# A change to a kernel

A Trainium2 kernel in raw Bass. Each change is traced through the code before it is run; then its result is given, and at the end why.

## The inputs

The reference program's inputs, by name, type and shape:

~~~text
L0_attn_x: float32 [2, 512, 256]
L0_attn_W_in: float32 [1312, 256]
L0_attn_conv_w: float32 [768, 4]
L0_attn_conv_b: float32 [768]
L0_attn_dt_bias: float32 [32]
L0_attn_A_log: float32 [32]
L0_attn_D: float32 [32]
L0_attn_norm_w: float32 [512]
L0_attn_W_out: float32 [256, 512]
L0_ffn_gate_w: float32 [256, 768]
L0_ffn_up_w: float32 [256, 768]
L0_ffn_down_w: float32 [768, 256]
L0_ffn_gate_scale: float32 [768]
L0_ffn_up_scale: float32 [768]
L0_ffn_down_scale: float32 [256]
~~~

## The kernel

This version passes the check below. Parts that the changes do not touch are left out, as marked.

~~~python
from contextlib import ExitStack
import concourse.bass as bass
from concourse import mybir
ALU = mybir.AluOpType
ACT = mybir.ActivationFunctionType
F32 = mybir.dt.float32
F32R = mybir.dt.float32r
BF16 = mybir.dt.bfloat16
U32 = mybir.dt.uint32
P = 128
LC = 64
NS = 128
HP = 16
LN_EPS = 1e-5
RMS_EPS = 1e-6
DT_MIN, DT_MAX = 0.001, 0.1
EXPONENT = 0x7F800000
E4M3_MIN_NORMAL = 2.0 ** -6
ROUND_TO_E4M3 = 1.5 * 2.0 ** 20
CONV_ORDER = (4, 5, 0, 1, 2, 3)
FFN0 = range(0, 12)
FFN1 = range(12, 24)
BANKS = [
# ... lines 24 to 36 left out
def number_jobs():
    found = {}
    for k, users in enumerate(BANKS):
        before, fills = None, 0
        for job in users:
            fills += job[0] not in ("inter", "down")
            found[job] = k, before, fills
            before = job
    return found
def mamba_and_ffn_block(nc, x, w_in, conv_w, conv_b, dt_bias, a_log, d_skip, norm_w, w_out,
                        gate_w, up_w, down_w, gate_scale, up_scale, down_scale, out):
    NB, S, DIM = x.shape
    H = a_log.shape[0]
    HID = norm_w.shape[0]
    CONV = conv_w.shape[0]
    I = gate_w.shape[1]
    TAPS = conv_w.shape[1]
    NT = S // P
    NN = NB * NT
    NC = S // LC
    KT = DIM // P
    NM = HID // P
    NV = CONV // P
    NI = I // P
    NG = H // 2
    GM = NG // NM
    SH = S // 2
    NP = NI * 2 * NB
    Z_STEPS = (4, 5, 7, 9)
    BY_TANH = NP // 2 - 1
    JOB = number_jobs()
    with ExitStack() as ctx:
        def sb(name, shape, dt=F32):
            return ctx.enter_context(nc.sbuf_tensor(name, shape, dt))
        def sem(name):
            return ctx.enter_context(nc.semaphore(name))
        bank = [ctx.enter_context(nc.psum_tensor(f"bank{i}", [P, 512], F32)) for i in range(8)]
        cs_dram = nc.dram_tensor("cs_scratch", [NB, H, S], F32).ap()
# ... lines 75 to 80 left out
        minus_half = sb("minus_half", [P, NT])
        convw = sb("convw", [P, NV, TAPS])
        convb = sb("convb", [P, NV])
        heads = sb("heads", [P, 4])
        dcol = sb("dcol", [P, NM])
# ... lines 86 to 106 left out
        xn_lo = sb("xn_lo", [P, NB, KT, S], F32R)
        xbc = sb("xbc", [P, NB, NV, S])
        sz = sb("sz", [P, NB, NM, S])
        dtA = sb("dtA", [P, S])
# ... lines 111 to 185 left out
        def wait_filled(eng, name, n=0):
            k, _, fills = JOB[name, n]
            eng.wait_ge(full[k], fills)
            return bank[k]
        def bank_of(name, n=0):
            return bank[JOB[name, n][0]]
        def states_before(c):
            return c - c // NC
        def wait_states_made(eng, n):
            c = 2 * n + 1 if (2 * n + 1) % NC != NC - 1 else 2 * n
            eng.wait_ge(state_ready, states_before(c) + 1)
        def by_head(ap, shape):
            return ap.unsqueeze(2).broadcast_to(shape)
        def read_out(name, n):
            kind, _, i = name.rpartition("_")
            i = int(i) if i.isdigit() else 0
            return {
# ... lines 203 to 205 left out
                "dt": lambda: (dt_exp, n + 1),
                "conv": lambda: (conv_done, n * NV + CONV_ORDER.index(i) + 1),
                "dtok": lambda: (dtok_step, 3 * n + 2),
                "cs": lambda: (cs_s_ready, 4 * n + 4),
# ... lines 210 to 224 left out
            def load_x(h):
                b, half = divmod(h, 2)
                sp.dma_start(x_sb[:, 2 * h:2 * h + 2, :],
                             x[b, half * SH:(half + 1) * SH, :].rearrange("(t p) k -> p t k", p=P)).then_inc(x_in[h], 16)
# ... lines 229 to 250 left out
            def store_cs(b):
                sp.wait_ge(csT_ready, b + 1)
                sp.dma_start(cs_dram[b], csT[:, :]).then_inc(cs_stored, 16)
# ... lines 254 to 268 left out
            def store(n):
                b, t = divmod(n, NT)
                sp.wait_ge(res_ready, n + 1)
                sp.dma_start(out[b, t * P:(t + 1) * P, :], x_sb[:, n, :]).then_inc(stored, 16)
# ... lines 273 to 284 left out
        def _(pool):
# ... lines 286 to 298 left out
            def reciprocal_std(b):
                pool.wait_ge(var_ready, b + 1)
                pool.wait_ge(half_ready, 1)
                pool.tensor_tensor(rstd[:, :], var_eps[:, :], minus_half[:, :], ALU.pow).then_inc(rstd_ready, 1)
            def round_weights(i, nat, q, arrived):
                pool.wait_ge(magic_ready, i + 1)
                pool.wait_ge(arrived, 16)
                pool.tensor_tensor(nat, nat, magic[i % 2], ALU.add).then_inc(added, 1)
                pool.wait_ge(added, i + 1)
                pool.tensor_tensor(q[:, :, :].rearrange("p k i -> p (k i)"), nat, magic[i % 2],
                                   ALU.subtract).then_inc(ffn_q_ready, 1)
            def segments(n, parts=(0, 1)):
                b, t = divmod(n, NT)
                pool.wait_ge(cs_spread[n % 3], 32 * (n // 3 + 1))
                pool.wait_ge(cs_s_ready, 4 * (b + 1))
                for part in parts:
                    gs = slice(part * NG // 2, (part + 1) * NG // 2)
                    seg = mix[:, n % 3, gs, :].rearrange("p g (e l) -> p g e l", l=LC)
                    at_s = cs_s[:, b, gs, 2 * t:2 * t + 2]
                    pool.tensor_tensor(seg, at_s.unsqueeze(3).broadcast_to([P, NG // 2, 2, LC]), seg,
                                       ALU.subtract).then_inc(seg_ready, 1)
            def decayed_x(n):
                b, t = divmod(n, NT)
                pool.wait_ge(decays_ready, 3 * (b + 1))
                pool.wait_ge(xdt_ready, n + 1)
                if n >= 2:
                    wait_states_made(pool, n - 2)
                pool.tensor_tensor(xw[:, n % 2, :].rearrange("p (h q) -> p h q", q=HP),
                                   xdt[:, n % 2, :].rearrange("p (h q) -> p h q", q=HP),
                                   by_head(decay_out[:, b, t, :], [P, H, HP]), ALU.mult).then_inc(xw_ready, 1)
            def fuse_low(k):
                pool.wait_ge(hi_ready, k + 1)
                if k >= 3:
                    pool.wait_ge(down_done, k - 2)
                pool.tensor_tensor(fuse_lo[:, k % 3, :], fuse[:, k % 3, :], fuse_hi[:, k % 3, :].bitcast(F32),
                                   ALU.subtract).then_inc(lo_ready, 1)
            def add_ffn(n):
                pool.wait_ge(ffn_out, n + 1)
                pool.tensor_tensor(x_sb[:, n, :], x_sb[:, n, :], ffn[:, n % 2, :], ALU.add).then_inc(ffn_added, 1)
            def sum_squares(n):
                pool.wait_ge(square_ready, n + 1)
                pool.tensor_tensor(sq2[:, :, :], square[:, 0:2, :], square[:, 2:4, :], ALU.add).then_inc(sq2_ready, 1)
                pool.wait_ge(sq2_ready, n + 1)
                if n:
                    wait_filled(pool, "out", n - 1)
                pool.tensor_tensor(sqsum[:, :], sq2[:, 0, :], sq2[:, 1, :], ALU.add).then_inc(sqsum_ready, 1)
            def reciprocal_rms(n):
                pool.wait_ge(ms_ready, n + 1)
                pool.tensor_tensor(rrms[:, n % 2:n % 2 + 1], ms[:, n % 2:n % 2 + 1], minus_half[:, 0:1],
                                   ALU.pow).then_inc(rrms_ready, 1)
# ... lines 349 to 354 left out
            pool.memset(btok[:, :, :, :], 0.0).then_inc(zeros_ready, 1)
            for j in range(NP // 2):
                fuse_low(j)
                if j == NI + 1:
# ... lines 359 to 365 left out
            for n in range(NN + 1):
                k = NP // 2 + 2 * n
                if n:
                    sum_squares(n - 1)
                if k < NP:
                    fuse_low(k)
                if n + 1 < NN:
                    decayed_x(n + 1)
                if k + 1 < NP:
                    fuse_low(k + 1)
                if n:
# ... lines 377 to 389 left out
        def _(pe):
            def claim(name, n=0):
                k, before, _ = JOB[name, n]
                if before:
                    pe.wait_ge(*read_out(*before))
                return bank[k]
            def fill(name, n=0):
                return full[JOB[name, n][0]]
            def turn(dst, src, n):
                return pe.transpose(dst, src, ident[0:n, 0:n])
            def turn_w_in(name, arrived, count, blocks):
                pe.wait_ge(arrived, count)
                for k in range(KT):
                    to = claim(f"{name}{k}")
                    for n, r in enumerate(blocks):
                        rows = P if r < 10 else H
                        src = w_nat[:, r, k * P:(k + 1) * P] if r < 10 else w_dt_nat[0:H, k * P:(k + 1) * P]
                        last = turn(to[:, n * P:n * P + rows], src, rows)
                    last.then_inc(fill(f"{name}{k}"), 1)
            def turn_w_out():
                pe.wait_ge(w_out_in, 16)
                for n in range(2):
                    to = claim(f"wo_{n}")
                    for i in range(2):
                        for r in range(2):
                            m = 2 * n + i
                            last = turn(to[:, i * DIM + r * P:i * DIM + (r + 1) * P],
                                        wo_nat[:, r, m * P:(m + 1) * P], P)
                    last.then_inc(fill(f"wo_{n}"), 1)
            def turn_xn(b):
                for k in range(KT):
                    to = claim(f"xn_{k}", b)
                    for t in range(NT):
                        pe.wait_ge(xn_ready, b * NT + t + 1)
                        last = turn(to[:, t * P:(t + 1) * P], xn[:, t, k * P:(k + 1) * P], P)
                    last.then_inc(fill(f"xn_{k}", b), 1)
            def in_projection(name, b, col):
                to = claim(name, b)
                ops = [(w, a, k) for w, a in ((w_hi, xn_hi), (w_lo, xn_hi), (w_hi, xn_lo)) for k in range(KT)]
                for n, (w, a, k) in enumerate(ops):
                    last = pe.matmul(to[:, :], w[:, k, col:col + P], a[:, b, k, :],
                                     start=(n == 0), stop=(n == len(ops) - 1))
                last.then_inc(fill(name, b), 1)
# ... lines 433 to 455 left out
            def turn_dt(b):
                to = claim("dtok", b)
                pe.wait_ge(da_ready, b + 1)
                for t in range(NT):
                    last = pe.transpose(to[:, t * 2 * H:(t + 1) * 2 * H], dtA[2 * H:4 * H, t * P:(t + 1) * P],
                                        ident[2 * H:4 * H, 2 * H:4 * H])
                last.then_inc(fill("dtok", b), 1)
            def gate_up(k):
                h, i = divmod(k, NI)
                b, half = divmod(h, 2)
                if k == 0:
                    pe.wait_ge(ffn_q_ready, 2)
                to = claim("gu", k)
                for at, q in ((0, gate_q), (SH, up_q)):
                    for n, (part, kt) in enumerate([(part, kt) for kt in range(KT) for part in (xn_hi, xn_lo)]):
                        last = pe.matmul(to[:, at:at + SH], q[:, kt, i * P:(i + 1) * P],
                                         part[:, b, kt, half * SH:(half + 1) * SH],
                                         start=(n == 0), stop=(n == 2 * KT - 1))
                last.then_inc(fill("gu", k), 1)
            def down(k):
                h, i = divmod(k, NI)
                to = claim("down", h) if i == 0 else bank_of("down", h)
                if k == 0:
                    pe.wait_ge(ffn_q_ready, 3)
                pe.wait_ge(lo_ready, k + 1)
                for t in range(2):
                    for part in (fuse_hi, fuse_lo):
                        last = pe.matmul(to[:, t * DIM:(t + 1) * DIM], part[:, k % 3, t * P:(t + 1) * P],
                                         down_q[:, i, :], start=(i == 0 and t == 0 and part is fuse_hi),
                                         stop=(i == NI - 1 and part is fuse_lo), skip_group_check=True)
                last.then_inc(down_done, 1)
            def turn_tokens(n):
                b, t = divmod(n, NT)
                cols = slice(t * P, (t + 1) * P)
                to = claim("xtok", n)
                for m in range(NM):
                    last = turn(to[:, m * P:(m + 1) * P], xbc[:, b, m, cols], P)
                last.then_inc(fill("xtok", n), 1)
                to = claim("btcb", n)
                turn(to[:, 0:P], xbc[:, b, 4, cols], P)
                pe.matmul(to[:, P:2 * P], xbc[:, b, 4, cols], xbc[:, b, 5, cols],
                          start=True, stop=True).then_inc(fill("btcb", n), 1)
            def chunk_state(c):
                n, e = divmod(c, 2)
                to = claim("s", c)
                if e == 0:
                    pe.wait_ge(btok_ready, 2 * n + 2)
                    pe.wait_ge(xw_ready, n + 1)
                pe.matmul(to[:, :], btok[:, n % 2, e, :], xw[:, n % 2, :], start=True,
                          stop=True).then_inc(fill("s", c), 1)
            def from_states(n):
                b, t = divmod(n, NT)
                to = claim("inter", n)
                for e in range(2):
                    if t or e:
                        c = 2 * n + e
                        pe.wait_ge(state_ready, states_before(c))
                        at = t * P + e * LC
                        pe.matmul(to[e * LC:(e + 1) * LC, :], xbc[:, b, 5, at:at + LC], state[:, c % 3, :],
                                  start=True, stop=True).then_inc(inter_done, 1)
            def within_chunks(n):
                b, t = divmod(n, NT)
                to = claim("y", n)
                if n == 0:
                    pe.wait_ge(diag_ready, NM)
                for m in range(NM):
                    pe.matmul(to[:, m * P:(m + 1) * P], diag_d[:, m, :], xbc[:, b, m, t * P:(t + 1) * P],
                              start=(m == 0), stop=False, skip_group_check=True)
                pe.wait_ge(xdiag_ready, 4 * n + 4)
                for m in range(NM):
                    if m % 2 == 0:
                        pe.wait_ge(mix_ready, 2 * n + m // 2 + 1)
                    for e in range(2):
                        for i in range(GM):
                            g = m * GM + i
                            at = m * P + e * LC
                            pe.matmul(to[32 * i:32 * (i + 1), at:at + LC],
                                      xdiag[:, n % 2, e, 32 * g:32 * (g + 1)],
                                      mix[:, n % 3, g, e * LC:(e + 1) * LC],
                                      start=False, stop=False, skip_group_check=True)
                pe.wait_ge(inter_ready, n + 1)
                for m in range(NM):
                    last = pe.matmul(to[:, m * P:(m + 1) * P], inter[:, n % 2, m * P:(m + 1) * P], ident[:, :],
                                     start=False, stop=True, skip_group_check=True)
                last.then_inc(fill("y", n), 1)
            def out_projection(n):
                b, t = divmod(n, NT)
                to = claim("out", n)
                if n == 0:
                    pe.wait_ge(wo_ready, NM)
                pe.wait_ge(y_ready, n + 1)
                for m in range(NM):
                    pe.matmul(to[:, 0:DIM], sz[:, b, m, t * P:(t + 1) * P], woT[:, m, :], start=(m == 0),
                              stop=(m == NM - 1), skip_group_check=True)
            def sum_of_squares(n):
                pe.wait_ge(sqsum_ready, n + 1)
                pe.matmul(bank_of("out", n)[:, DIM:DIM + 1], sqsum[:, :], ones[:, :], start=False, stop=True,
                          skip_group_check=True).then_inc(fill("out", n), 1)
            def convolved(n, b):
                i = CONV_ORDER[n]
                in_projection(f"conv_{i}", b, HID + i * P)
            def dt_projection(b):
                in_projection("dt", b, 2 * HID + 2 * NS + H - P)
            pe.wait_ge(ident_ready, 1)
            turn_w_in("w_b", w_b_in, 32, (8, 9, 10))
            turn_xn(0)
            turn_w_in("w_a", w_a_in, 16, range(4, 8))
            pe.wait_ge(w_lo_ready, 2)
            pe.wait_ge(xn_lo_ready, KT)
            dt_projection(0)
            convolved(0, 0)
            convolved(1, 0)
            turn_w_out()
            pe.wait_ge(w_lo_ready, 4)
            convolved(2, 0)
            turn_dt(0)
            convolved(3, 0)
            turn_w_in("w_c", w_c_in, 16, range(0, 4))
            convolved(4, 0)
            convolved(5, 0)
            pe.wait_ge(w_lo_ready, 6)
            for i in range(NM):
                in_projection(f"z_{i}", 0, i * P)
            turn_xn(1)
            gate_up(0)
            gate_up(1)
            sums_of_da(0)
            gate_up(2)
            pe.wait_ge(xn_lo_ready, 2 * KT)
            dt_projection(1)
            convolved(0, 1)
            convolved(1, 1)
            for j in range(NP // 2):
                if 1 < j < NP // 2 - 1:
                    gate_up(j + 1)
                if j + 2 < NV:
                    convolved(j + 2, 1)
                elif j in Z_STEPS:
                    in_projection(f"z_{Z_STEPS.index(j)}", 1, Z_STEPS.index(j) * P)
                if j:
                    down(j - 1)
                if j == 2:
                    turn_dt(1)
                if j == NV:
                    pe.wait_ge(silu_done, NV)
                    turn_tokens(0)
                if j == NV + 4:
                    sums_of_da(1)
                if j == NV + 5:
                    turn_tokens(1)
            for n in range(NN):
                k = NP // 2 + 2 * n
                chunk_state(2 * n)
                if n and n + 1 < NN:
                    if n + 1 == NT:
                        pe.wait_ge(silu_done, 2 * NV)
                    turn_tokens(n + 1)
                if k < NP:
                    gate_up(k)
                if n:
                    out_projection(n - 1)
                if k <= NP:
                    down(k - 1)
                if n % NT < NT - 1:
                    chunk_state(2 * n + 1)
                if k < NP:
                    gate_up(k + 1)
                if n:
                    sum_of_squares(n - 1)
                if k < NP:
                    down(k)
                from_states(n)
                within_chunks(n)
            out_projection(NN - 1)
            sum_of_squares(NN - 1)
        @block.scalar
        def _(act):
            with nc.allow_non_contiguous_dma(reason="small parameters"):
                act.dma_start(heads[3 * H:4 * H, 0:1],
                              dt_bias.rearrange("(h o) -> h o", o=1)).then_inc(front_params_in, 16)
                act.dma_start(heads[3 * H:4 * H, 1:2],
                              a_log.rearrange("(h o) -> h o", o=1)).then_inc(front_params_in, 16)
                act.dma_start(convw[:, :, :], conv_w.rearrange("(m p) k -> p m k", p=P)).then_inc(front_params_in, 16)
                act.dma_start(convb[:, :], conv_b.rearrange("(m p) -> p m", p=P)).then_inc(front_params_in, 16)
                act.dma_start(normw[:, :], norm_w.rearrange("(m p) -> p m", p=P)).then_inc(norm_w_in, 16)
            def weights_high(name, col, width):
                for k in range(KT):
                    src = wait_filled(act, f"{name}{k}")
                    act.activation(w_hi[:, k, col:col + width], src[:, 0:width], ACT.Copy).then_inc(w_hi_ready, 1)
            def xn_high(b):
                for k in range(KT):
                    src = wait_filled(act, f"xn_{k}", b)
                    act.activation(xn_hi[:, b, k, :], src[:, :], ACT.Copy).then_inc(xn_hi_ready, 1)
            def layer_norm():
                act.wait_ge(shift_ready, 1)
                wait_filled(act, "xn_1", 0)
                for t in range(NT):
                    act.activation(xn[:, t, :], x_sb[:, NT + t, :], ACT.Identity, bias=shift[:, t:t + 1],
                                   scale=rstd[:, t:t + 1]).then_inc(xn_ready, 1)
            def softplus(b, between=lambda: None):
                src = wait_filled(act, "dt", b)
                if b:
                    wait_filled(act, "dtok", b - 1)
                act.activation(dtA[3 * H:4 * H, :], src[3 * H:4 * H, :], ACT.Exp,
                               bias=heads[3 * H:4 * H, 0:1]).then_inc(dt_exp, 1)
                between()
                act.wait_ge(dt_exp, b + 1)
                act.activation(dtA[3 * H:4 * H, :], dtA[3 * H:4 * H, :], ACT.Ln, bias=1.0).then_inc(dt_ln, 1)
            def last_tap(n, b):
                i = CONV_ORDER[n]
                src = wait_filled(act, f"conv_{i}", b)
                if b and n == 0:
                    act.wait_ge(ffn_q_ready, 2)
                act.activation(xbc[:, b, i, :], src[:, :], ACT.Identity, bias=convb[:, i:i + 1],
                               scale=convw[:, i, TAPS - 1:TAPS]).then_inc(tap_done, 1)
            def w_out_normed():
                act.wait_ge(norm_w_in, 16)
                for m in range(NM):
                    src = wait_filled(act, f"wo_{m // 2}")
                    act.activation(woT[:, m, :], src[:, (m % 2) * DIM:(m % 2 + 1) * DIM], ACT.Copy,
                                   scale=normw[:, m:m + 1]).then_inc(wo_ready, 1)
            def diagonals():
                act.wait_ge(d_skip_in, 16 * NM)
                for m in range(NM):
                    act.activation(diag_d[:, m, :], ident[:, :], ACT.Copy, scale=dcol[:, m:m + 1]).then_inc(diag_ready, 1)
            def cs_by_head(b):
                src = wait_filled(act, "csT", b)
                if b:
                    act.wait_ge(cs_stored, 16 * b)
                act.activation(csT[:, :], src[0:H, :], ACT.Copy).then_inc(csT_ready, 1)
            def decays(b):
                src = wait_filled(act, "cs", b)
                act.activation(decay_in[:, b, :, :], src[:, 0:P].rearrange("p (t h) -> p t h", h=H),
                               ACT.Exp).then_inc(decays_ready, 1)
                act.activation(decay_out[:, b, :, :], src[:, P:2 * P].rearrange("p (t h) -> p t h", h=H),
                               ACT.Exp).then_inc(decays_ready, 1)
                act.activation(decay_all[:, b, :, :], src[:, 2 * P:4 * P].rearrange("p (c h) -> p c h", h=H),
                               ACT.Exp).then_inc(decays_ready, 1)
            def silu_conv(n, b):
                i = CONV_ORDER[n]
                act.wait_ge(conv_done, b * NV + n + 1)
                act.activation(xbc[:, b, i, :], xbc[:, b, i, :], ACT.Silu).then_inc(silu_done, 1)
            def silu_z(i, b):
                src = wait_filled(act, f"z_{i}", b)
                if b and i == 0:
                    act.wait_ge(ffn_q_ready, 3)
                act.activation(sz[:, b, i, :], src[:, :], ACT.Silu).then_inc(sz_ready, 1)
            def gate(k):
                i = k % NI
                src = wait_filled(act, "gu", k)
                if k >= 3:
                    act.wait_ge(lo_ready, k - 2)
                if k < BY_TANH:
                    act.activation(fuse[:, k % 3, :], src[:, 0:SH], ACT.Silu,
                                   scale=gscale[:, i:i + 1]).then_inc(gate_ready, 1)
                else:
                    if k == BY_TANH:
                        act.wait_ge(half_scales_ready, 1)
                    act.activation(fuse[:, k % 3, :], src[:, 0:SH], ACT.Tanh,
                                   scale=half_gscale[:, i:i + 1]).then_inc(gate_ready, 1)
            def fuse_high(k):
                act.wait_ge(fuse_ready, k + 1)
                if k >= 3:
                    act.wait_ge(down_done, k - 2)
                act.activation(fuse_hi[:, k % 3, :], fuse[:, k % 3, :], ACT.Copy).then_inc(hi_ready, 1)
            def b_tokens(n):
                src = wait_filled(act, "btcb", n)
                act.wait_ge(zeros_ready, 2)
                if n >= 2:
                    wait_states_made(act, n - 2)
                for e in range(2):
                    rows = slice(e * LC, (e + 1) * LC)
                    act.activation(btok[rows, n % 2, e, :], src[rows, 0:P], ACT.Copy).then_inc(btok_ready, 1)
            def spread_x(n):
                act.wait_ge(xdt_ready, n + 1)
                act.wait_ge(zeros_ready, 2)
                if n >= 2:
                    wait_filled(act, "y", n - 2)
                pick = lambda ap: ap.rearrange("p (g j q) -> p g j q", j=2, q=HP)
                for e in range(2):
                    for j in range(2):
                        act.activation(pick(xdiag[j * LC:(j + 1) * LC, n % 2, e, :])[:, :, j, :],
                                       pick(xdt[e * LC:(e + 1) * LC, n % 2, :])[:, :, j, :],
                                       ACT.Copy).then_inc(xdiag_ready, 1)
            def cap_segments(n, part):
                seg = mix[:, n % 3, part * NG // 2:(part + 1) * NG // 2, :]
                act.wait_ge(seg_ready, 2 * n + part + 1)
                act.activation(seg, seg, ACT.Relu).then_inc(seg_capped, 1)
            def exp_segments(n, part):
                seg = mix[:, n % 3, part * NG // 2:(part + 1) * NG // 2, :]
                act.wait_ge(seg_capped, 2 * n + part + 1)
                act.activation(seg, seg, ACT.Exp, scale=-1.0).then_inc(seg_exp, 1)
            def squares(n):
                b, t = divmod(n, NT)
                act.wait_ge(y_ready, n + 1)
                if n:
                    act.wait_ge(sq2_ready, n)
                act.activation(square[:, :, :], sz[:, b, :, t * P:(t + 1) * P], ACT.Square).then_inc(square_ready, 1)
            weights_high("w_b", HID + 512, 2 * P + H)
            xn_high(0)
            act.wait_ge(front_params_in, 4 * 16)
            act.activation(heads[3 * H:4 * H, 2:3], heads[3 * H:4 * H, 1:2], ACT.Exp).then_inc(a_exp, 1)
            weights_high("w_a", HID, 512)
            softplus(0)
            last_tap(0, 0)
            last_tap(1, 0)
            w_out_normed()
            last_tap(2, 0)
            last_tap(3, 0)
            weights_high("w_c", 0, 512)
            last_tap(4, 0)
            last_tap(5, 0)
            diagonals()
            silu_conv(0, 0)
            silu_conv(1, 0)
            silu_z(0, 0)
            silu_z(1, 0)
            layer_norm()
            xn_high(1)
            silu_z(2, 0)
            silu_z(3, 0)
            act.wait_ge(scales_in, 3 * 16)
            gate(0)
            gate(1)
            silu_conv(2, 0)
            silu_conv(3, 0)
            fuse_high(0)
            cs_by_head(0)
            gate(2)
            decays(0)
            softplus(1, between=lambda: last_tap(0, 1))
            last_tap(1, 1)
            for j in range(NP // 2):
                if 1 < j < NP // 2 - 1:
                    gate(j + 1)
                if j + 2 < NV:
                    last_tap(j + 2, 1)
                elif j in Z_STEPS:
                    silu_z(Z_STEPS.index(j), 1)
                if j + 1 < NP // 2:
                    fuse_high(j + 1)
                if 0 < j <= NV - NM:
                    silu_conv(NM + j - 1, 0)
                if NM <= j < NM + NV:
                    silu_conv(j - NM, 1)
                if j == NV + 1:
                    b_tokens(0)
                    spread_x(0)
                    cap_segments(0, 0)
                    cap_segments(0, 1)
            exp_segments(0, 0)
            exp_segments(0, 1)
            for n in range(NN):
                k = NP // 2 + 2 * n
                if k < NP:
                    gate(k)
                if n == 0:
                    cs_by_head(1)
                    decays(1)
                else:
                    squares(n - 1)
                if n + 1 < NN:
                    b_tokens(n + 1)
                if k < NP:
                    fuse_high(k)
                if n + 1 < NN:
                    spread_x(n + 1)
                if k < NP:
                    gate(k + 1)
                    fuse_high(k + 1)
                if n + 1 < NN:
                    for part in range(2):
                        cap_segments(n + 1, part)
                        exp_segments(n + 1, part)
            squares(NN - 1)
        @block.vector
        def _(dve):
            def masks():
                dve.wait_ge(masks_step, 5)
                dve.memset(whole[0:LC, 0, :], 1.0).then_inc(masks_ready, 1)
                dve.memset(whole[LC:P, 1, :], 1.0).then_inc(masks_ready, 1)
                dve.memset(tri[0:LC, LC:P], 0.0).then_inc(masks_ready, 1)
                dve.memset(suffix[LC:P, 0:LC], 0.0).then_inc(masks_ready, 1)
                for e in range(2):
                    dve.tensor_copy(causal[e * LC:(e + 1) * LC, :],
                                    tri[e * LC:(e + 1) * LC, e * LC:(e + 1) * LC]).then_inc(masks_ready, 1)
                dve.memset(ones[:, :], 1.0).then_inc(masks_ready, 1)
            def layer_norm_stats(b):
                for t in range(NT):
                    if t % 2 == 0:
                        dve.wait_ge(x_in[2 * b + t // 2], 16)
                    if b and t == 0:
                        dve.wait_ge(xn_ready, NT * b)
                    dve.bn_stats(stats[:, t, :], x_sb[:, b * NT + t, :]).then_inc(stats_done, 1)
                for t in range(NT):
                    dve.wait_ge(stats_done, b * NT + t + 1)
                    dve.bn_aggr(meanvar[:, t, :], stats[:, t, :]).then_inc(meanvar_done, 1)
                dve.wait_ge(meanvar_done, NT * (b + 1))
                dve.tensor_scalar(var_eps[:, :], meanvar[:, :, 1], LN_EPS, None, ALU.add).then_inc(var_ready, 1)
            def layer_norm(b):
                dve.wait_ge(rstd_ready, b + 1)
                if b:
                    wait_filled(dve, "xn_1", b - 1)
                for t in range(NT):
                    dve.tensor_scalar(xn[:, t, :], x_sb[:, b * NT + t, :], meanvar[:, t, 0:1], rstd[:, t:t + 1],
                                      ALU.subtract, ALU.mult).then_inc(xn_ready, 1)
            def minus_mean(b):
                dve.wait_ge(rstd_ready, b + 1)
                dve.scalar_tensor_tensor(out=shift[:, :], in0=meanvar[:, :, 0], scalar=-1.0, in1=rstd[:, :],
                                         op0=ALU.mult, op1=ALU.mult).then_inc(shift_ready, 1)
            def weights_low(name, n, col, width):
                for k in range(KT):
                    src = wait_filled(dve, f"{name}{k}")
                    dve.wait_ge(w_hi_ready, n + k + 1)
                    dve.tensor_tensor(w_lo[:, k, col:col + width], src[:, 0:width],
                                      w_hi[:, k, col:col + width].bitcast(F32),
                                      ALU.subtract).then_inc(w_lo_ready, 1)
            def magic_numbers(i, nat, arrived):
                dve.wait_ge(arrived, 16)
                if i >= 2:
                    dve.wait_ge(ffn_q_ready, i - 1)
                dve.tensor_scalar(magic[i % 2].bitcast(U32), nat.bitcast(U32), EXPONENT, None,
                                  ALU.bitwise_and).then_inc(expo_step, 1)
                dve.wait_ge(expo_step, i + 1)
                dve.tensor_scalar(magic[i % 2], magic[i % 2], E4M3_MIN_NORMAL, ROUND_TO_E4M3, ALU.max,
                                  ALU.mult).then_inc(magic_ready, 1)
            def xn_low(b):
                for k in range(KT):
                    src = wait_filled(dve, f"xn_{k}", b)
                    dve.wait_ge(xn_hi_ready, b * KT + k + 1)
                    dve.tensor_tensor(xn_lo[:, b, k, :], src[:, :], xn_hi[:, b, k, :].bitcast(F32),
                                      ALU.subtract).then_inc(xn_lo_ready, 1)
            def time_steps(b):
                dve.wait_ge(dt_ln, b + 1)
                dt = dtA[3 * H:4 * H, :]
                dve.tensor_scalar(dt, dt, DT_MIN, DT_MAX, ALU.max, ALU.min).then_inc(dt_clipped, 1)
                dve.wait_ge(dt_clipped, b + 1)
                dve.tensor_scalar(dtA[2 * H:3 * H, :], dt, heads[3 * H:4 * H, 3:4], None,
                                  ALU.mult).then_inc(da_ready, 1)
            def other_taps(*ns, b):
                for k in range(1, TAPS):
                    for at, n in enumerate(ns):
                        i = CONV_ORDER[n]
                        src = bank_of(f"conv_{i}", b)
                        if k == 1:
                            dve.wait_ge(tap_done, b * NV + n + 1)
                        else:
                            dve.wait_ge(tap_step, (b * NV + ns[0]) * (TAPS - 2) + (k - 2) * len(ns) + at + 1)
                        done = tap_step if k < TAPS - 1 else conv_done
                        dve.scalar_tensor_tensor(out=xbc[:, b, i, k:S], in0=src[:, 0:S - k],
                                                 scalar=convw[:, i, TAPS - 1 - k:TAPS - k], in1=xbc[:, b, i, k:S],
                                                 op0=ALU.mult, op1=ALU.add).then_inc(done, 1)
            def split_da(b):
                src = wait_filled(dve, "dtok", b)[:, 0:NT * 2 * H].rearrange("p (t h) -> p t h", h=2 * H)
                if b:
                    wait_filled(dve, "cs", b - 1)
                da = src[:, :, 0:H]
                dve.tensor_copy(dtok[:, b, :, :], src[:, :, H:2 * H]).then_inc(dtok_ready, 1)
                dve.tensor_copy(da_hi[:, :, :], da).then_inc(dtok_step, 1)
                dve.wait_ge(dtok_step, 3 * b + 1)
                dve.tensor_tensor(rest1[:, :, :], da, da_hi[:, :, :], ALU.subtract).then_inc(dtok_step, 1)
                dve.wait_ge(dtok_step, 3 * b + 2)
                dve.tensor_copy(da_mid[:, :, :], rest1[:, :, :]).then_inc(dtok_step, 1)
                dve.wait_ge(dtok_step, 3 * b + 3)
                dve.tensor_tensor(da_lo[:, :, :], rest1[:, :, :], da_mid[:, :, :], ALU.subtract).then_inc(da_split, 1)
            def chunk_sums(b):
                src = bank_of("cs", b)
                dve.wait_ge(decays_ready, 3 * (b + 1))
                for j in range(2):
                    for e in range(2):
                        rows = slice(e * LC, (e + 1) * LC)
                        pick = lambda ap: ap.rearrange("p t (g j) -> p t g j", j=2)[:, :, :, j]
                        dve.tensor_copy(
                            cs_s[j * LC:(j + 1) * LC, b, :, e:NC:2].rearrange("p g t -> p t g"),
                            pick(src[rows, 0:P].rearrange("p (t h) -> p t h", t=NT))).then_inc(cs_s_ready, 1)
            def x_times_dt(n):
                b, t = divmod(n, NT)
                src = wait_filled(dve, "xtok", n)
                dve.wait_ge(dtok_ready, b + 1)
                if n >= 2:
                    dve.wait_ge(xdiag_ready, 4 * n - 4)
                    dve.wait_ge(xw_ready, n - 1)
                dve.tensor_tensor(xdt[:, n % 2, :].rearrange("p (h q) -> p h q", q=HP),
                                  src[:, :].rearrange("p (h q) -> p h q", q=HP),
                                  by_head(dtok[:, b, t, :], [P, H, HP]), ALU.mult).then_inc(xdt_ready, 1)
            def masked_cb(n):
                dve.wait_ge(masks_ready, 7)
                dve.wait_ge(btok_ready, 2 * n + 2)
                src = bank_of("btcb", n)
                for e in range(2):
                    rows = slice(e * LC, (e + 1) * LC)
                    for j in range(2):
                        dve.tensor_tensor(cbm[j * LC:(j + 1) * LC, n % 2, e, :],
                                          src[rows, P + e * LC:P + (e + 1) * LC], causal[rows, :],
                                          ALU.mult).then_inc(cbm_ready, 1)
            def next_state(c):
                first = c % NC == 0
                b = c // NC
                src = wait_filled(dve, "s", c)
                new = state[:, (c + 1) % 3, :]
                n = states_before(c)
                if n >= 3:
                    dve.wait_ge(inter_done, n - 2)
                if first:
                    dve.tensor_copy(new, src[:, :]).then_inc(state_ready, 1)
                else:
                    dve.wait_ge(state_ready, n)
                    dve.tensor_tensor(new.rearrange("p (h q) -> p h q", q=HP),
                                      state[:, c % 3, :].rearrange("p (h q) -> p h q", q=HP),
                                      by_head(decay_all[:, b, c % NC, :], [P, H, HP]), ALU.mult).then_inc(state_scaled, 1)
                    dve.wait_ge(state_scaled, n - b)
                    dve.tensor_tensor(new, new, src[:, :], ALU.add).then_inc(state_ready, 1)
            def scale_inter(n):
                b, t = divmod(n, NT)
                if n >= 2:
                    wait_filled(dve, "y", n - 2)
                if t == 0:
                    dve.memset(inter[0:LC, n % 2, :], 0.0).then_inc(inter_zero, 1)
                    dve.wait_ge(inter_zero, b + 1)
                dve.wait_ge(inter_done, states_before(2 * n + 1))
                rows = slice(LC if t == 0 else 0, P)
                count = P - rows.start
                src = bank_of("inter", n)
                dve.tensor_tensor(inter[rows, n % 2, :].rearrange("p (h q) -> p h q", q=HP),
                                  src[rows, :].rearrange("p (h q) -> p h q", q=HP),
                                  by_head(decay_in[rows, b, t, :], [count, H, HP]), ALU.mult).then_inc(inter_ready, 1)
            def ffn_scales():
                dve.wait_ge(scales_in, 3 * 16)
                dve.tensor_scalar(half_gscale[:, :], gscale[:, :], 0.5, None, ALU.mult).then_inc(half_scales_ready, 1)
                dve.wait_ge(half_scales_ready, 1)
                dve.tensor_tensor(guscale[:, :], half_gscale[:, :], uscale[:, :], ALU.mult).then_inc(scales_ready, 1)
            def fuse_up(k):
                src = bank_of("gu", k)
                scale = uscale
                dve.wait_ge(gate_ready, k + 1)
                if k >= BY_TANH:
                    scale = guscale
                    dve.scalar_tensor_tensor(out=fuse[:, k % 3, :], in0=fuse[:, k % 3, :], scalar=1.0,
                                             in1=src[:, 0:SH], op0=ALU.add, op1=ALU.mult).then_inc(tanh_applied, 1)
                    dve.wait_ge(tanh_applied, k - BY_TANH + 1)
                    dve.wait_ge(scales_ready, 1)
                dve.scalar_tensor_tensor(out=fuse[:, k % 3, :], in0=src[:, SH:2 * SH], scalar=scale[:, k % NI:k % NI + 1],
                                         in1=fuse[:, k % 3, :], op0=ALU.mult, op1=ALU.mult).then_inc(fuse_ready, 1)
            def mix_tile(n, part):
                if part == 0:
                    dve.wait_ge(cbm_ready, 4 * n + 4)
                dve.wait_ge(seg_exp, 2 * n + part + 1)
                seg = mix[:, n % 3, part * NG // 2:(part + 1) * NG // 2, :]
                cb = cbm[:, n % 2, :, :].rearrange("p e l -> p (e l)")
                dve.tensor_tensor(seg, seg, cb.unsqueeze(1).broadcast_to([P, NG // 2, P]),
                                  ALU.mult).then_inc(mix_ready, 1)
            def gated(n):
                b, t = divmod(n, NT)
                cols = slice(t * P, (t + 1) * P)
                src = wait_filled(dve, "y", n)
                dve.wait_ge(sz_ready, NM * (b + 1))
                dve.tensor_tensor(sz[:, b, :, cols], src[:, :].rearrange("p (m l) -> p m l", m=NM), sz[:, b, :, cols],
                                  ALU.mult).then_inc(y_ready, 1)
            def ffn_result(h):
                src = wait_filled_down(h)
                for t in range(2):
                    n = 2 * h + t
                    if n >= 2:
                        dve.wait_ge(ffn_added, n - 1)
                    dve.tensor_tensor(ffn[:, n % 2, :], src[:, t * DIM:(t + 1) * DIM], dscale[:, :],
                                      ALU.mult).then_inc(ffn_out, 1)
            def wait_filled_down(h):
                dve.wait_ge(down_done, NI * (h + 1))
                return bank_of("down", h)
            def mean_square(n):
                src = wait_filled(dve, "out", n)
                if n >= 2:
                    dve.wait_ge(rrms_ready, n - 1)
                dve.tensor_scalar(ms[:, n % 2:n % 2 + 1], src[:, DIM:DIM + 1], 1.0 / HID, RMS_EPS, ALU.mult,
                                  ALU.add).then_inc(ms_ready, 1)
            def result(n):
                dve.wait_ge(rrms_ready, n + 1)
                dve.wait_ge(ffn_added, n + 1)
                src = bank_of("out", n)
                dve.scalar_tensor_tensor(out=x_sb[:, n, :], in0=src[:, 0:DIM], scalar=rrms[:, n % 2:n % 2 + 1],
                                         in1=x_sb[:, n, :], op0=ALU.mult, op1=ALU.add).then_inc(res_ready, 1)
            layer_norm_stats(0)
            layer_norm(0)
            masks()
            weights_low("w_b", 0, HID + 512, 2 * P + H)
            xn_low(0)
            dve.wait_ge(a_exp, 1)
            dve.tensor_scalar(heads[3 * H:4 * H, 3:4], heads[3 * H:4 * H, 2:3], -1.0, None,
                              ALU.mult).then_inc(a_neg, 1)
            magic_numbers(0, gate_nat, gate_in)
            weights_low("w_a", 2, HID, 512)
            dve.wait_ge(a_neg, 1)
            time_steps(0)
            magic_numbers(1, up_nat, up_in)
            other_taps(0, 1, b=0)
            weights_low("w_c", 4, 0, 512)
            layer_norm_stats(1)
            split_da(0)
            magic_numbers(2, down_nat, down_in)
            minus_mean(1)
            other_taps(2, 3, b=0)
            xn_low(1)
            fuse_up(0)
            fuse_up(1)
            other_taps(4, 5, b=0)
            ffn_scales()
            chunk_sums(0)
            other_taps(0, b=1)
            time_steps(1)
            other_taps(1, b=1)
            for j in range(NP // 2):
                if j == NI:
                    ffn_result(0)
                if j + 2 < NP // 2:
                    fuse_up(j + 2)
                if j + 2 < NV:
                    other_taps(j + 2, b=1)
                if j == 2:
                    split_da(1)
                if j == NV:
                    x_times_dt(0)
                    masked_cb(0)
            for n in range(NN):
                k = NP // 2 + 2 * n
                if n:
                    gated(n - 1)
                    mix_tile(n, 0)
                next_state(2 * n)
                if n == 0:
                    mix_tile(0, 0)
                    mix_tile(0, 1)
                if k < NP:
                    fuse_up(k)
                if n == 0:
                    ffn_result(1)
                    chunk_sums(1)
                if n + 1 < NN:
                    x_times_dt(n + 1)
                    masked_cb(n + 1)
                if n:
                    mix_tile(n, 1)
                if n == 0:
                    scale_inter(0)
                if n % NT < NT - 1:
                    next_state(2 * n + 1)
                if n == 3:
                    ffn_result(2)
                if n == 6:
                    ffn_result(3)
                if k < NP:
                    fuse_up(k + 1)
                if n:
                    scale_inter(n)
                if n:
                    mean_square(n - 1)
                    result(n - 1)
            gated(NN - 1)
            mean_square(NN - 1)
            result(NN - 1)
_INS = ['L0_attn_x', 'L0_attn_W_in', 'L0_attn_conv_w', 'L0_attn_conv_b', 'L0_attn_dt_bias', 'L0_attn_A_log',
        'L0_attn_D', 'L0_attn_norm_w', 'L0_attn_W_out', 'L0_ffn_gate_w', 'L0_ffn_up_w', 'L0_ffn_down_w',
        'L0_ffn_gate_scale', 'L0_ffn_up_scale', 'L0_ffn_down_scale']
def kernel(**inputs):
    import numpy as _np
    import concourse.bacc as _bacc
    from concourse import mybir as _mybir
    from concourse.bass_utils import run_bass_kernel_spmd as _run
    nc = _bacc.Bacc("TRN2", target_bir_lowering=False, num_devices=1)
    arrays, args = {}, []
    for name in _INS:
        a = _np.ascontiguousarray(inputs[name])
        arrays[f"in_{name}"] = a
        args.append(nc.dram_tensor(f"in_{name}", a.shape, _mybir.dt.from_np(a.dtype), kind="ExternalInput").ap())
    shape = inputs['L0_attn_x'].shape
    args.append(nc.dram_tensor("out_0", shape, _mybir.dt.float32, kind="ExternalOutput").ap())
    mamba_and_ffn_block(nc, *args)
    r = _run(nc, [arrays], core_ids=[0])
    return r.results[0]["out_0"]
~~~

## The check

Each version is built for the chip and then run in the instruction-level simulator with its race detector on. The run must end, and the outputs must be finite and agree with the reference within bounds. A version can fail by a data race, a semaphore race, a deadlock, NaN or inf, wrong values, a read of memory that it has not written, or a refusal by the build. The simulator fills memory that was never written with NaN and refuses most reads of bytes that still belong to an earlier tile.

## Change 1, to the kernel above

~~~diff
--- before.py
+++ after.py
@@ -586,8 +586,8 @@
             convolved(0, 1)
             convolved(1, 1)
             for j in range(NP // 2):
-                if 1 < j < NP // 2 - 1:
-                    gate_up(j + 1)
+                if 0 < j < NP // 2 - 2:
+                    gate_up(j + 2)
                 if j + 2 < NV:
                     convolved(j + 2, 1)
                 elif j in Z_STEPS:
@@ -780,27 +780,31 @@
             silu_conv(2, 0)
             silu_conv(3, 0)
             fuse_high(0)
+            fuse_high(1)
             cs_by_head(0)
             gate(2)
             decays(0)
             softplus(1, between=lambda: last_tap(0, 1))
             last_tap(1, 1)
+            fuse_high(2)
             for j in range(NP // 2):
-                if 1 < j < NP // 2 - 1:
-                    gate(j + 1)
+                if 0 < j < NP // 2 - 2:
+                    gate(j + 2)
                 if j + 2 < NV:
                     last_tap(j + 2, 1)
                 elif j in Z_STEPS:
                     silu_z(Z_STEPS.index(j), 1)
-                if j + 1 < NP // 2:
-                    fuse_high(j + 1)
+                if 0 < j < NP // 2 - 2:
+                    fuse_high(j + 2)
                 if 0 < j <= NV - NM:
                     silu_conv(NM + j - 1, 0)
                 if NM <= j < NM + NV:
                     silu_conv(j - NM, 1)
+                if j == NV:
+                    b_tokens(0)
                 if j == NV + 1:
-                    b_tokens(0)
                     spread_x(0)
+                if j == NV + 2:
                     cap_segments(0, 0)
                     cap_segments(0, 1)
             exp_segments(0, 0)
@@ -1059,6 +1063,7 @@
             fuse_up(1)
             other_taps(4, 5, b=0)
             ffn_scales()
+            fuse_up(2)
             chunk_sums(0)
             other_taps(0, b=1)
             time_steps(1)
@@ -1066,7 +1071,7 @@
             for j in range(NP // 2):
                 if j == NI:
                     ffn_result(0)
-                if j + 2 < NP // 2:
+                if 0 < j < NP // 2 - 2:
                     fuse_up(j + 2)
                 if j + 2 < NV:
                     other_taps(j + 2, b=1)
~~~

### Trace

1. Hunks in order.
 - PE loop: `gate_up(j + 1)` for 1<j<NP//2-1 becomes `gate_up(j + 2)` for 0<j<NP//2-2. This touches the `gu` banks and their `full` counters.
 - ACT prologue: `fuse_high(1)` is added before `cs_by_head(0)`, and `fuse_high(2)` after `last_tap(1, 1)`. These touch `fuse`, `fuse_hi` and `hi_ready`.
 - ACT loop: `gate(j + 2)` and `fuse_high(j + 2)` run under the same new bound. `b_tokens(0)` moves to j=NV, `spread_x(0)` stays at NV+1, and the `cap_segments` pair moves to NV+2.
 - DVE prologue: `fuse_up(2)` is added after `ffn_scales()`.
 - DVE loop: `fuse_up(j + 2)` takes the new bound.

2. Constants. `FFN0 = range(0, 12)` and `FFN1 = range(12, 24)` give NP=24, NP//2=12, NI=6 with NB=2. CONV_ORDER gives NV=6, Z_STEPS gives NM=4, and BY_TANH=11. The new bound runs j=1..9.

3. Is each index issued exactly once, in order? PE: 0,1,2 in the prologue, then 3..11, then 12 onward in the n loop. ACT `gate`: the same. ACT `fuse_high`: 0,1,2, then 3..11 (formerly 0, then 1..11). DVE `fuse_up`: 0,1,2, then 3..11 (formerly 0,1, then 2..11). So `gate_ready`, `fuse_ready` and `hi_ready` still count by k, and "k + 1" thresholds keep their meaning.

4. Prologue cycle around `fuse_up(2)`. It waits `gate_ready` 3. ACT reaches `gate(2)` after `fuse_high(1)`, which waits `fuse_ready` 2 from `fuse_up(1)`, earlier on DVE and needing only `gate(1)`. `gate(2)` also needs PE `gate_up(2)`, behind `sums_of_da(0)`, whose body is left out.
 Could `gate_up(2)` claim a bank whose previous reader is `chunk_sums(0)`, now behind `fuse_up(2)`? `chunk_sums` waits `decays_ready` 3 from `decays(0)`, which follows `gate(2)` on ACT in both versions. Such a claim would already have deadlocked the passing version, so it does not exist.

5. `fuse_high(2)` waits `fuse_ready` 3 from `fuse_up(2)`, which depends on nothing after `fuse_high(2)` on ACT. With k=2 there is no `down_done` wait, and `fuse_hi` slot 2 is fresh. DVE `other_taps(0, b=1)` needs `last_tap(0, 1)`, which lies ahead of `fuse_high(2)`. No cycle.

6. First trips. j=0: PE does `convolved(2, 1)`, ACT `last_tap(2, 1)`, DVE `other_taps(2, b=1)`.
 j=1: PE `gate_up(3)`, `convolved(3, 1)`, `down(0)`. ACT `gate(3)` waits `lo_ready` 1, which is Pool `fuse_low(0)` after `hi_ready` 1; met. DVE `fuse_up(3)` waits `gate_ready` 4. ACT `fuse_high(3)` waits `fuse_ready` 4 and `down_done` 1. `down(0)` waits `lo_ready` 1 and `ffn_q_ready` 3, neither depending on this ACT trip.

7. Does `convolved(3, 1)`, now between `gate_up(3)` and `down(0)`, wait on something blocked? BANKS is left out. In the old order DVE `fuse_up(3)` at j=1 needed `gate_up(3)` from PE j=2, after `convolved(3, 1)`. So that claim could not depend on DVE work beyond j=0. The same argument holds for every j, `z` steps and `turn_dt(1)` included. That closes it for DVE readers. ACT readers (`silu_z`) run before `fuse_high` in their trip.

8. Bank order for `gu`. `claim` waits on the previous job in the bank's list, so issue order must agree with list order. The `gu` jobs keep their mutual order and only move earlier. Trouble would need a second-batch conv or z job listed ahead of a `gu` of 3..11 in one bank. The list is left out, so this stays a residual risk. With two or three banks given to FFN0, `gate_up(j + 2)` waits on `fuse_up(j)` or `fuse_up(j - 1)`, both earlier than DVE trip j; even a single bank waits on `fuse_up(j + 1)` of trip j-1.

9. Slot reuse, k%3, middle trip j=5, k=7, slot 1. `gate(7)` overwrites `fuse` slot 1 after `lo_ready` 5, so `fuse_low(4)` has read it; that in turn followed `hi_ready` 5, so `fuse_high(4)` has read it too. `fuse_high(7)` overwrites `fuse_hi` after `down_done` 5, so `down(4)` is complete, and it had waited `lo_ready` 5. `fuse_low(7)` still waits `down_done` 5. Running further ahead does not outrun three slots.

10. j=6. DVE `ffn_result(0)` waits `down_done` 6, from PE `down(5)` of trip 6, which needs `lo_ready` 6, that is `fuse_high(5)` from ACT trip 3. Ahead of it `gate_up(8)` needs at most `fuse_up(7)` from DVE trip 5. Then `fuse_up(8)` and `x_times_dt(0)` run, and `masked_cb(0)` waits `btok_ready` 2.
 ACT trip 6 offers `b_tokens(0)` after `fuse_high(8)`, which needs `fuse_up(8)`, ahead of `masked_cb(0)` on DVE, and `down_done` 6. `b_tokens` waits for `btcb`, filled in PE `turn_tokens(0)` at j=6, and `zeros_ready` 2. No cycle.

11. Bank conflict on `btcb`: `masked_cb` reads it only after `btok_ready` 2*n+2, so the ACT reads finish first. The PSUM page of the Trainium skill counts even two simultaneous reads of one bank and quadrant as a collision, so this wait matters, and it is intact. `gate` and `fuse_up` on one `gu` bank are likewise separated by `gate_ready`, and the new positions do not alter that.

12. `spread_x(0)` at j=7 waits `xdt_ready` 1, from DVE trip 6. `cap_segments` at j=8 waits `seg_ready` 1 and 2; the Pool calls of `segments` that supply them are left out, and moving their consumer later cannot tighten it. `exp_segments(0, ...)` still follows the loop.

13. Last trip j=9: `gate(11)` waits `lo_ready` 9, `fuse_low(8)`, behind the unseen Pool block. The visible Pool routines such a block could call wait on DVE trip 6 or earlier setup. `half_scales_ready` is set in the DVE prologue. `fuse_up(11)` waits `tanh_applied` 1 and `scales_ready`. `fuse_high(11)` waits `down_done` 9, `down(8)` in PE trip 9. At n=0 `down(11)` waits `lo_ready` 12, supplied by Pool j=11.

14. Operands: `fuse_up(2)` reads `uscale`, and `ffn_scales()` just before it waits `scales_in` 48. `gate_up(3..11)` uses b=0 of `xn_hi` and `xn_lo`, already awaited. No new operand forms appear.

15. Weighing: every printed wait for the deeper run-ahead is satisfied, with no fault found. The riskiest new access is `fuse_high(j + 2)` overwriting `fuse_hi`, closed by `act.wait_ge(down_done, k - 2)`. The remaining doubt is an unseen bank order that could deadlock. The forecast is a pass.

Verdict before the run: it passes the check (chance of passing: 88 in 100).

### Result

The version passed the check.

## Why change 1 passed

A near version deadlocked:

~~~text
DeadlockException: Deadlock detected!
simulate(): machine quiescent with 47 timeline(s) still parked — deadlock:
  core 0 I-1828: parked on SemWait { wait: SyncWait { sync_type: semaphore, id: 184, ant_name: Some("fuse_ready"), wait_mode: sem_ge_imm, wait_value: Some(10), wait_reg: None }, receive_overhead_ns: 4 }
  core 0 I-201: parked on SemWait { wait: SyncWait { sync_type: semaphore, id: 185, ant_name: Some("hi_ready"), wait_mode: sem_ge_imm, wait_value: Some(10), wait_reg: None }, receive_overhead_ns: 8 }
[cut]
~~~

From that version to this one:

~~~diff
--- before.py
+++ after.py
@@ -801,7 +801,9 @@
                 if NM <= j < NM + NV:
                     silu_conv(j - NM, 1)
+                if j == NV:
+                    b_tokens(0)
                 if j == NV + 1:
-                    b_tokens(0)
                     spread_x(0)
+                if j == NV + 2:
                     cap_segments(0, 0)
                     cap_segments(0, 1)
~~~

The tight spot is `masked_cb(0)` on DVE in trip j=NV=6, which waits `dve.wait_ge(btok_ready, 2 * n + 2)`, that is 2.

In the near version ACT issued `b_tokens(0)` at j=NV+1=7, behind `fuse_high(9)`. That call waits `fuse_ready` 10, which only `fuse_up(9)` supplies, and DVE issues `fuse_up(9)` in trip 7, behind `masked_cb(0)`. So ACT waits for DVE and DVE for ACT. The message shows a `fuse_ready` wait parked at 10 and a `hi_ready` wait at 10, which is `fuse_low(9)` on Pool starving in turn. The printed part of the message does not show the `btok_ready` wait, but the printed code forces that link.

Here `if j == NV: b_tokens(0)` puts the call in trip 6, behind `fuse_high(8)`. That needs `fuse_up(8)`, which DVE issues in trip 6 before `masked_cb(0)`. No cycle remains.

The original kernel also had `b_tokens(0)` at j=7, but behind `fuse_high(j + 1)`, again `fuse_high(8)`, which protected it. Whether moving `cap_segments` was also needed is not run.

The deciding rule comes from the code: each engine's queue passes its waits in the order written, so a producer must not stand behind a wait that needs its own consumer's later work.

On a chip. No chip run of this version is shown, and a pass in the simulator leaves that open.

The trace in hindsight. The forecast was right. Step 10 decided it: `fuse_high(8)` "needs `fuse_up(8)`, ahead of `masked_cb(0)` on DVE" is exactly what breaks the near version's cycle.

Step 8 is too narrow in saying that trouble "would need a second-batch conv or z job": `gate_up(4)` now also comes before `turn_dt(1)`, `gate_up(8)` before `turn_tokens(0)`, and `gate_up(3)` and `gate_up(9)` before `down(0)` and `down(6)`, so a `dtok`, `xtok`, `btcb` or `down` job listed ahead of such a `gu` job in its bank would deadlock too. Step 15 ranked the `fuse_hi` overwrite as riskiest, while the near version's run points to the `b_tokens(0)` position.

Steps 4, 7 and 8 argued around the left-out `BANKS` and `sums_of_da`, and steps 12 and 13 around the left-out Pool block. The pass settles the deadlock doubts of steps 8 and 13 for the simulator's run.

To carry over. When one engine's pipelined step is moved further ahead in a loop, recheck every other producer behind it in the same trip: its new wait must be met by work the other engine issues before the wait on that producer.
